# DLRM tower: a 26-by-26 Gram block, PSUM evacuation shared by two engines in the last supertile, and regrouped split-precision layer products

A Trainium2 kernel in raw Bass, reviewed for correctness before it was run.

## The reference

~~~python
import numpy as np
import jax
import jax.numpy as jnp
def _softmax(x, axis=-1):
    return jax.nn.softmax(x, axis=axis)
def _gelu(x):
    return jax.nn.gelu(x, approximate=True)
def _silu(x):
    return jax.nn.silu(x)
def _sigmoid(x):
    return jax.nn.sigmoid(x)
def _layernorm(x, axis=-1, eps=1e-05):
    m = jnp.mean(x, axis=axis, keepdims=True)
    v = jnp.var(x, axis=axis, keepdims=True)
    return (x - m) / jnp.sqrt(v + eps)
def _scatter_add(tgt, idx, src, axis=0):
    return tgt.at[idx].add(src)
def _segment_sum(src, seg, n):
    return jax.ops.segment_sum(src, seg, n)
kernel_name = 'mk_dlrm_tower_d1_rec_r8_695d39'
def setup_inputs(seed: int=0):
    np.random.seed(seed)
    _w = jnp.asarray
    def _rec_inputs():
        import jax
        import jax.numpy as jnp
        _tk = jax.random.key(seed)
        ids = jnp.stack([jax.random.randint(jax.random.fold_in(_tk, 200 + f), (2048,), 0, v, jnp.int32) for f, v in enumerate([1000, 1250, 1250, 1000, 12500, 125000, 1250, 12500, 1250, 1000, 1250, 12500, 1000, 12500, 12500, 12500, 1000, 12500, 12500, 1000, 1250, 1000, 1000, 1000, 1250, 1000])], axis=1)
        tbl_0 = 0.05 * jax.random.normal(jax.random.fold_in(_tk, 500 + 0), (1000, 128), jnp.float32)
        tbl_1 = 0.05 * jax.random.normal(jax.random.fold_in(_tk, 500 + 1), (1250, 128), jnp.float32)
        tbl_2 = 0.05 * jax.random.normal(jax.random.fold_in(_tk, 500 + 2), (1250, 128), jnp.float32)
        tbl_3 = 0.05 * jax.random.normal(jax.random.fold_in(_tk, 500 + 3), (1000, 128), jnp.float32)
        tbl_4 = 0.05 * jax.random.normal(jax.random.fold_in(_tk, 500 + 4), (12500, 128), jnp.float32)
        tbl_5 = 0.05 * jax.random.normal(jax.random.fold_in(_tk, 500 + 5), (125000, 128), jnp.float32)
        tbl_6 = 0.05 * jax.random.normal(jax.random.fold_in(_tk, 500 + 6), (1250, 128), jnp.float32)
        tbl_7 = 0.05 * jax.random.normal(jax.random.fold_in(_tk, 500 + 7), (12500, 128), jnp.float32)
        tbl_8 = 0.05 * jax.random.normal(jax.random.fold_in(_tk, 500 + 8), (1250, 128), jnp.float32)
        tbl_9 = 0.05 * jax.random.normal(jax.random.fold_in(_tk, 500 + 9), (1000, 128), jnp.float32)
        tbl_10 = 0.05 * jax.random.normal(jax.random.fold_in(_tk, 500 + 10), (1250, 128), jnp.float32)
        tbl_11 = 0.05 * jax.random.normal(jax.random.fold_in(_tk, 500 + 11), (12500, 128), jnp.float32)
        tbl_12 = 0.05 * jax.random.normal(jax.random.fold_in(_tk, 500 + 12), (1000, 128), jnp.float32)
        tbl_13 = 0.05 * jax.random.normal(jax.random.fold_in(_tk, 500 + 13), (12500, 128), jnp.float32)
        tbl_14 = 0.05 * jax.random.normal(jax.random.fold_in(_tk, 500 + 14), (12500, 128), jnp.float32)
        tbl_15 = 0.05 * jax.random.normal(jax.random.fold_in(_tk, 500 + 15), (12500, 128), jnp.float32)
        tbl_16 = 0.05 * jax.random.normal(jax.random.fold_in(_tk, 500 + 16), (1000, 128), jnp.float32)
        tbl_17 = 0.05 * jax.random.normal(jax.random.fold_in(_tk, 500 + 17), (12500, 128), jnp.float32)
        tbl_18 = 0.05 * jax.random.normal(jax.random.fold_in(_tk, 500 + 18), (12500, 128), jnp.float32)
        tbl_19 = 0.05 * jax.random.normal(jax.random.fold_in(_tk, 500 + 19), (1000, 128), jnp.float32)
        tbl_20 = 0.05 * jax.random.normal(jax.random.fold_in(_tk, 500 + 20), (1250, 128), jnp.float32)
        tbl_21 = 0.05 * jax.random.normal(jax.random.fold_in(_tk, 500 + 21), (1000, 128), jnp.float32)
        tbl_22 = 0.05 * jax.random.normal(jax.random.fold_in(_tk, 500 + 22), (1000, 128), jnp.float32)
        tbl_23 = 0.05 * jax.random.normal(jax.random.fold_in(_tk, 500 + 23), (1000, 128), jnp.float32)
        tbl_24 = 0.05 * jax.random.normal(jax.random.fold_in(_tk, 500 + 24), (1250, 128), jnp.float32)
        tbl_25 = 0.05 * jax.random.normal(jax.random.fold_in(_tk, 500 + 25), (1000, 128), jnp.float32)
        _rk = jax.random.fold_in(_tk, 7)
        r_dense_features = -0.000520686 + 1.00062 * jax.random.normal(jax.random.fold_in(_rk, 101), (2048, 128), jnp.float32)
        W_top1 = 0.0405887 * jax.random.normal(jax.random.fold_in(_tk, 801), (607, 512), jnp.float32)
        W_top2 = 0.0441942 * jax.random.normal(jax.random.fold_in(_tk, 802), (512, 256), jnp.float32)
        W_top3 = 0.0625 * jax.random.normal(jax.random.fold_in(_tk, 803), (256, 1), jnp.float32)
        b_top1 = jnp.zeros((512,), jnp.float32)
        b_top2 = jnp.zeros((256,), jnp.float32)
        return (r_dense_features, ids, tbl_0, tbl_1, tbl_2, tbl_3, tbl_4, tbl_5, tbl_6, tbl_7, tbl_8, tbl_9, tbl_10, tbl_11, tbl_12, tbl_13, tbl_14, tbl_15, tbl_16, tbl_17, tbl_18, tbl_19, tbl_20, tbl_21, tbl_22, tbl_23, tbl_24, tbl_25, W_top1, b_top1, W_top2, b_top2, W_top3)
    r_dense_features, ids, tbl_0, tbl_1, tbl_2, tbl_3, tbl_4, tbl_5, tbl_6, tbl_7, tbl_8, tbl_9, tbl_10, tbl_11, tbl_12, tbl_13, tbl_14, tbl_15, tbl_16, tbl_17, tbl_18, tbl_19, tbl_20, tbl_21, tbl_22, tbl_23, tbl_24, tbl_25, W_top1, b_top1, W_top2, b_top2, W_top3 = _rec_inputs()
    def _L0_rec_setup():
        import jax, jax.numpy as jnp
        import numpy as np
        F = 26
        B, D = (2048, 128)
        _IU0, _IU1 = np.triu_indices(F + 1, k=1)
        _IU0 = jnp.asarray(_IU0)
        _IU1 = jnp.asarray(_IU1)
        key = jax.random.key(seed)
        k1, k2 = jax.random.split(key)
        dense_features = jax.random.normal(k1, (B, D), dtype=jnp.float32)
        sparse_features = jax.random.normal(k2, (B, F, D), dtype=jnp.float32)
        return {'dense_features': dense_features, 'sparse_features': sparse_features}
    _L0_rec_all = _L0_rec_setup()
    _L0_rec_in = {k: v for k, v in _L0_rec_all.items() if k in ()}
    del _L0_rec_all
    return {'r_dense_features': r_dense_features, 'ids': ids, 'tbl_0': tbl_0, 'tbl_1': tbl_1, 'tbl_2': tbl_2, 'tbl_3': tbl_3, 'tbl_4': tbl_4, 'tbl_5': tbl_5, 'tbl_6': tbl_6, 'tbl_7': tbl_7, 'tbl_8': tbl_8, 'tbl_9': tbl_9, 'tbl_10': tbl_10, 'tbl_11': tbl_11, 'tbl_12': tbl_12, 'tbl_13': tbl_13, 'tbl_14': tbl_14, 'tbl_15': tbl_15, 'tbl_16': tbl_16, 'tbl_17': tbl_17, 'tbl_18': tbl_18, 'tbl_19': tbl_19, 'tbl_20': tbl_20, 'tbl_21': tbl_21, 'tbl_22': tbl_22, 'tbl_23': tbl_23, 'tbl_24': tbl_24, 'tbl_25': tbl_25, 'W_top1': W_top1, 'b_top1': b_top1, 'W_top2': W_top2, 'b_top2': b_top2, 'W_top3': W_top3}
def reference(r_dense_features, ids, tbl_0, tbl_1, tbl_2, tbl_3, tbl_4, tbl_5, tbl_6, tbl_7, tbl_8, tbl_9, tbl_10, tbl_11, tbl_12, tbl_13, tbl_14, tbl_15, tbl_16, tbl_17, tbl_18, tbl_19, tbl_20, tbl_21, tbl_22, tbl_23, tbl_24, tbl_25, W_top1, b_top1, W_top2, b_top2, W_top3):
    import jax
    import jax.numpy as jnp
    def _L0_rec_ref(dense_features, sparse_features):
        import jax, jax.numpy as jnp
        import numpy as np
        F = 26
        B, D = (2048, 128)
        _IU0, _IU1 = np.triu_indices(F + 1, k=1)
        _IU0 = jnp.asarray(_IU0)
        _IU1 = jnp.asarray(_IU1)
        combined = jnp.concatenate([dense_features[:, None, :], sparse_features], axis=1)
        interactions = jnp.einsum('bfd,bgd->bfg', combined, combined)
        interactions_flat = interactions[:, _IU0, _IU1]
        return jnp.concatenate([dense_features, interactions_flat], axis=1)
    e = jnp.stack([tbl_0[ids[:, 0]], tbl_1[ids[:, 1]], tbl_2[ids[:, 2]], tbl_3[ids[:, 3]], tbl_4[ids[:, 4]], tbl_5[ids[:, 5]], tbl_6[ids[:, 6]], tbl_7[ids[:, 7]], tbl_8[ids[:, 8]], tbl_9[ids[:, 9]], tbl_10[ids[:, 10]], tbl_11[ids[:, 11]], tbl_12[ids[:, 12]], tbl_13[ids[:, 13]], tbl_14[ids[:, 14]], tbl_15[ids[:, 15]], tbl_16[ids[:, 16]], tbl_17[ids[:, 17]], tbl_18[ids[:, 18]], tbl_19[ids[:, 19]], tbl_20[ids[:, 20]], tbl_21[ids[:, 21]], tbl_22[ids[:, 22]], tbl_23[ids[:, 23]], tbl_24[ids[:, 24]], tbl_25[ids[:, 25]]], axis=1)
    z = _L0_rec_ref(r_dense_features, e)
    z = z.reshape(z.shape[0], -1)
    h = jnp.concatenate([z, r_dense_features], axis=1)
    h = jnp.maximum(h @ W_top1 + b_top1, 0.0)
    h = jnp.maximum(h @ W_top2 + b_top2, 0.0)
    y = h @ W_top3
    return y
_drawn_inputs = setup_inputs
def setup_inputs(seed=0):
    import zlib
    import numpy as np
    out = dict(_drawn_inputs(seed))
    spreads = {'b_top1': (0.0, 0.1), 'b_top2': (0.0, 0.1)}
    factors = {}
    for name, (base, spread) in spreads.items():
        noise = np.random.default_rng([zlib.crc32(name.encode()), seed]).standard_normal(out[name].shape)
        drawn = base * np.exp(spread * noise) if base else spread * noise
        out[name] = jnp.asarray(drawn.astype(out[name].dtype))
    for name, factor in factors.items():
        out[name] = (out[name] * factor).astype(out[name].dtype)
    return out
~~~

## The kernel before

This version passed the check below.

~~~python
from contextlib import ExitStack
import concourse.bass as bass
from concourse import mybir
BATCH, FIELDS, DIM = 2048, 26, 128
HOT = [0, 3, 9, 12, 16, 19, 21]
COLD = [f for f in range(FIELDS) if f not in HOT]
HOT_SIZE = 1000
HOT_CHUNKS = 8
HOT_ROWS = HOT_SIZE // HOT_CHUNKS
HOT_BUFFERS = 4
ROWS = FIELDS + 1
PLACES = [0] + [f + 1 for f in COLD] + [f + 1 for f in HOT]
COLD_SLOTS = 1 + len(COLD)
PADDED = 32
PAIRS = ROWS * (ROWS - 1) // 2
PAIR_CHUNKS = 3
CHUNK = PAIRS // PAIR_CHUNKS
SUPER = 256
SUPERS = BATCH // SUPER
HALVES = SUPER // 128
QUADS = 4
STATIONARY = (QUADS - 1) * PADDED + ROWS
GROUPS = SUPER // QUADS
GRAM_CHUNK = 8
GRAM_CHUNKS = GROUPS // GRAM_CHUNK
HALF_CHUNKS = GRAM_CHUNKS // HALVES
HIDDEN1, HIDDEN2 = 512, 256
N1, N2 = HIDDEN1 // 128, HIDDEN2 // 128
COLS_PER_BANK = 8
TURNS = (ROWS - 1 + COLS_PER_BANK - 1) // COLS_PER_BANK
HOT_BANKS = [list(range(k, min(k + 2, len(HOT)))) for k in range(0, len(HOT), 2)]
COLD_BANKS = [list(range(k, min(k + 4, COLD_SLOTS))) for k in range(0, COLD_SLOTS, 4)]
W2_SLOT = 12
N_HOT, N_COLD = len(HOT_BANKS), len(COLD_BANKS)
COLD_TURNS = HALVES * N_COLD
DVE_COLD = COLD_TURNS // 2
ACT_STORES = N_HOT + COLD_TURNS - DVE_COLD
X_BANKS = 2
COLD_PS = [3, 4, 2, 5, 6]
LAST_PS = [0, 1, 7, 3, 2]
TURN_PS = [2, 3, 4, 5]
def gathers_of(bank):
    return len([slot for slot in COLD_BANKS[bank] if slot > 0])
def columns_of(turn):
    return [c for c in range(turn * COLS_PER_BANK, (turn + 1) * COLS_PER_BANK) if c < ROWS - 1]
def pair_start(col):
    return col * (ROWS - 1) - col * (col - 1) // 2
def pair_order():
    order = []
    for p in range(ROWS):
        for q in range(p + 1, ROWS):
            low, high = sorted((PLACES[p], PLACES[q]))
            order.append(pair_start(low) + high - low - 1)
    return order
def build(nc, dense, ids, hot_ids, tables, w_dense, w_pairs, w_2, b1, b2, w_3, out):
    f32, f32r, i32 = mybir.dt.float32, mybir.dt.float32r, mybir.dt.int32
    ALU, ACT = mybir.AluOpType, mybir.ActivationFunctionType
    ctx = ExitStack()
    def sb(name, shape, dt=f32):
        return ctx.enter_context(nc.sbuf_tensor(name, shape, dt))
    def sem(name):
        return ctx.enter_context(nc.semaphore(name))
    with ctx:
        ident = sb("ident", [128, 128])
        row_number = sb("row_number", [128, HOT_CHUNKS])
        row_number_int = sb("row_number_int", [128, HOT_CHUNKS], i32)
        index = sb("index", [128, HALVES, len(COLD)], i32)
        cold_rows = sb("cold_rows", [128, HALVES, COLD_SLOTS, DIM])
        hot_index = sb("hot_index", [128, len(HOT), SUPER], i32)
        hot_hi = sb("hot_hi", [HOT_ROWS, len(HOT), HOT_CHUNKS, DIM], f32r)
        hot_lo = sb("hot_lo", [HOT_ROWS, len(HOT), HOT_CHUNKS, DIM], f32r)
        onehot = sb("onehot", [HOT_ROWS, HOT_BUFFERS, HOT_CHUNKS, SUPER], f32r)
        x = sb("x", [DIM, GROUPS, QUADS, PADDED])
        gram = sb("gram", [128, ROWS, GROUPS])
        dense_hi, dense_lo = sb("dense_hi", [DIM, SUPER], f32r), sb("dense_lo", [DIM, SUPER], f32r)
        pairs_hi = sb("pairs_hi", [CHUNK, PAIR_CHUNKS, SUPER], f32r)
        pairs_lo = sb("pairs_lo", [CHUNK, PAIR_CHUNKS, SUPER], f32r)
        hidden = sb("hidden", [128, (N1 + N2) * SUPER])
        h1_hi, h1_lo = sb("h1_hi", [128, N1, SUPER], f32r), sb("h1_lo", [128, N1, SUPER], f32r)
        wd_hi, wd_lo = sb("wd_hi", [DIM, HIDDEN1], f32r), sb("wd_lo", [DIM, HIDDEN1], f32r)
        wp_hi = sb("wp_hi", [CHUNK, PAIR_CHUNKS, HIDDEN1], f32r)
        wp_lo = sb("wp_lo", [CHUNK, PAIR_CHUNKS, HIDDEN1], f32r)
        w2_hi, w2_lo = sb("w2_hi", [128, N1, HIDDEN2], f32r), sb("w2_lo", [128, N1, HIDDEN2], f32r)
        w3_sb = sb("w3_sb", [128, N2])
        bias_1 = sb("bias_1", [128, N1])
        bias_2 = sb("bias_2", [128, N2])
        y = sb("y", [128, BATCH // 128])
        table_size = HOT_CHUNKS * DIM
        staged = x[0:HOT_ROWS].rearrange("p j s r -> p (j s r)").rearrange("p (t n) -> p t n", n=table_size)
        wd_staged = hidden[:, 0:2 * HIDDEN1].rearrange("p (t n) -> p t n", t=2)
        wp_staged = hidden[0:CHUNK, 0:PAIR_CHUNKS * HIDDEN1].rearrange("p (c n) -> p c n", c=PAIR_CHUNKS)
        w2_staged = cold_rows[:, HALVES - 1, W2_SLOT:W2_SLOT + N1 * HIDDEN2 // DIM, :]
        w2_staged = w2_staged.rearrange("p r d -> p (r d)").rearrange("p (c n) -> p c n", c=N1)
        pairs = hidden[0:GROUPS, 0:QUADS * PAIRS].rearrange("j (s k) -> j s k", s=QUADS)
        h1 = hidden[:, 0:N1 * SUPER].rearrange("p (n b) -> p n b", n=N1)
        h2 = hidden[:, N1 * SUPER:(N1 + N2) * SUPER].rearrange("p (n b) -> p n b", n=N2)
        ps = ctx.enter_context(nc.psum_tensor("ps", [128, 8, 512], f32))
        ps_m = ps[:, 2:4, :]
        ps_gram = ps[:, 4:8, :].rearrange("p k (q n) -> p (k q) n", n=128)
        ids_loaded = [sem(f"ids_loaded_{h}") for h in range(HALVES)]
        dense_loaded = [sem(f"dense_loaded_{h}") for h in range(HALVES)]
        hot_ids_loaded = sem("hot_ids_loaded")
        table_loaded = [sem(f"table_loaded_{t}") for t in range(len(HOT))]
        hi_ready, lo_ready = sem("hi_ready"), sem("lo_ready")
        gathered = [[sem(f"gathered_{h}_{b}") for b in range(N_COLD)] for h in range(HALVES)]
        small_weights_loaded = sem("small_weights_loaded")
        weights_staged = [sem(f"weights_staged_{k}") for k in range(3)]
        wd_summed = sem("wd_summed")
        weights_hi, weights_lo = sem("weights_hi"), sem("weights_lo")
        padding_cleared = sem("padding_cleared")
        cleared = sem("cleared")
        ident_ready = sem("ident_ready")
        numbered = sem("numbered")
        row_number_ready = sem("row_number_ready")
        onehot_ready = sem("onehot_ready")
        hot_read = sem("hot_read")
        cold_turned = sem("cold_turned")
        stored_act, stored_dve = sem("stored_act"), sem("stored_dve")
        dense_split = [sem("dense_split_act"), sem("dense_split_dve")]
        gram_ready = sem("gram_ready")
        gram_stored = sem("gram_stored")
        cols_turned = sem("cols_turned")
        cols_stored = [sem("cols_stored_act"), sem("cols_stored_dve")]
        pairs_turned = sem("pairs_turned")
        pairs_split = [sem("pairs_split_act"), sem("pairs_split_dve")]
        l1_ready, l2_ready, l3_ready = sem("l1_ready"), sem("l2_ready"), sem("l3_ready")
        h1_stored = sem("h1_stored")
        h1_split = [sem("h1_split_act"), sem("h1_split_dve")]
        h2_stored = sem("h2_stored")
        y_stored = sem("y_stored")
        y_sent = sem("y_sent")
        def cold_stored(m):
            return m // 2 + 1, (m + 1) // 2
        block = ctx.enter_context(nc.Block())
        @block.sync
        def _(sp):
            def load_ids(h, i):
                sp.dma_start(index[:, h, :], ids[:, h, bass.ds(i, 1), :].rearrange("p o f -> p (o f)")
                             ).then_inc(ids_loaded[h], 16)
            def load_dense(h, i):
                sp.dma_start(cold_rows[:, h, 0, :], dense[:, h, bass.ds(i, 1), :].rearrange("p o d -> p (o d)")
                             ).then_inc(dense_loaded[h], 16)
            def load_hot_ids(i):
                src = hot_ids[bass.ds(i, 1), :].rearrange("o n -> (o n)").partition_broadcast(128)
                sp.dma_start(hot_index[:, :, :].rearrange("p t b -> p (t b)"), src).then_inc(hot_ids_loaded, 16)
            load_ids(0, 0)
            for t in range(len(HOT)):
                sp.dma_start(staged[:, t, :], tables[HOT[t]].rearrange("(p c) d -> p (c d)", c=HOT_CHUNKS)
                             ).then_inc(table_loaded[t], 16)
                if t == 0:
                    load_hot_ids(0)
            load_ids(1, 0)
            load_dense(0, 0)
            load_dense(1, 0)
            for dst, src in ((w3_sb[:, :], w_3), (bias_1[:, :], b1), (bias_2[:, :], b2)):
                sp.dma_start(dst, src).then_inc(small_weights_loaded, 16)
            sp.dma_start(w2_staged, w_2).then_inc(weights_staged[0], 16)
            sp.dma_start(wd_staged, w_dense).then_inc(weights_staged[1], 16)
            def load_next(i, first):
                for h in range(HALVES):
                    for b in range(N_COLD):
                        sp.wait_ge(gathered[h][b], (i + 1) * gathers_of(b) * 16)
                    sp.nop(nofuse=True)
                    load_ids(h, i + 1)
                    if h == 0:
                        sp.wait_ge(onehot_ready, (i + 1) * len(HOT))
                        sp.nop(nofuse=True)
                        load_hot_ids(i + 1)
                    if first and h == 0:
                        sp.wait_ge(weights_lo, 2)
                        sp.dma_start(wp_staged, w_pairs).then_inc(weights_staged[2], 16)
                    sp.wait_ge(cold_turned, i * COLD_TURNS + h * N_COLD + 1)
                    sp.nop(nofuse=True)
                    load_dense(h, i + 1)
            load_next(0, True)
            with sp.Fori(1, SUPERS - 1) as i:
                load_next(i, False)
            sp.wait_ge(y_stored, SUPERS + 1)
            sp.dma_start(out, y[:, :]).then_inc(y_sent, 16)
            sp.wait_ge(y_sent, 16)
        @block.gpsimd
        def _(pool):
            pool.memset(ident[:, :], 0.0).then_inc(cleared, 1)
            pool.iota(row_number_int[:, :], pattern=[[1, HOT_CHUNKS]], base=0,
                      channel_multiplier=HOT_CHUNKS).then_inc(numbered, 1)
            pool.wait_ge(cleared, 1)
            pool.affine_select(out=ident[:, :], in_=ident[:, :], compare_op=ALU.not_equal, fill=1.0,
                               base=0, pattern=[[-1, 128]], channel_multiplier=1).then_inc(ident_ready, 1)
            def gather(i, first):
                for h in range(HALVES):
                    pool.wait_ge(ids_loaded[h], (i + 1) * 16)
                    pool.nop(nofuse=True)
                    for b in range(N_COLD):
                        if first and h == HALVES - 1 and b == W2_SLOT // 4:
                            pool.wait_ge(weights_lo, 1)
                            pool.nop(nofuse=True)
                        if not first:
                            pool.wait_ge(cold_turned, i * COLD_TURNS + (h * N_COLD + b + 1 - COLD_TURNS))
                            pool.nop(nofuse=True)
                        for slot in COLD_BANKS[b]:
                            if slot > 0:
                                pool.indirect_dma_start(
                                    cold_rows[:, h, slot, :], None, tables[COLD[slot - 1]],
                                    bass.IndirectOffsetOnAxis(ap=index[:, h, slot - 1:slot], axis=0),
                                ).then_inc(gathered[h][b], 16)
            gather(0, True)
            with pool.Fori(1, SUPERS) as i:
                gather(i, False)
        def cold_bank(m, last):
            return (LAST_PS if last and m >= N_COLD else COLD_PS)[m % N_COLD]
        def cold_store(m, last):
            h, b = divmod(m, N_COLD)
            slots = COLD_BANKS[b]
            src = ps[:, cold_bank(m, last), 0:len(slots) * 128].rearrange("d (r b) -> d r b", b=128)
            js = slice(h * GROUPS // HALVES, (h + 1) * GROUPS // HALVES)
            return x[:, js, :, slots[0]:slots[-1] + 1].rearrange("d j s r -> d r (j s)"), src
        def hot_store(a):
            n, first = len(HOT_BANKS[a]), COLD_SLOTS + HOT_BANKS[a][0]
            src = ps[:, a % X_BANKS, 0:n * SUPER].rearrange("d (r b) -> d r b", b=SUPER)
            return x[:, :, :, first:first + n].rearrange("d j s r -> d r (j s)"), src
        def gram_copy(c, s):
            at = (c % 2) * GRAM_CHUNK
            src = ps_gram[PADDED * s:PADDED * s + ROWS, at:at + GRAM_CHUNK, s * ROWS:(s + 1) * ROWS]
            dst = gram[PADDED * s:PADDED * s + ROWS, :, c * GRAM_CHUNK:(c + 1) * GRAM_CHUNK]
            return dst.rearrange("g f j -> g j f"), src
        def store_columns(engine, copy, i, t, odd):
            engine.wait_ge(cols_turned, i * TURNS + t + 1)
            for k, f in enumerate(columns_of(t)):
                if k % 2 == odd:
                    n = ROWS - 1 - f
                    at = odd * GROUPS
                    src = ps[at:at + GROUPS, TURN_PS[t], (k // 2) * 128:(k // 2 + 1) * 128]
                    src = src.rearrange("j (s g) -> j s g", s=QUADS)
                    done = copy(pairs[:, :, pair_start(f):pair_start(f) + n], src[:, :, f + 1:ROWS])
            return done
        dense_x = x[:, :, :, 0:1].rearrange("d j s r -> d (j s r)")
        def l1_out(n, last):
            banks = ps[:, 0:2, :] if last else ps_m
            return banks[:, n // 2, (n % 2) * SUPER:(n % 2 + 1) * SUPER]
        def turned_pairs(part, dst):
            chunks = [0, 1] if part == 0 else [2]
            src = ps_m[0:CHUNK, part, 0:len(chunks) * SUPER].rearrange("p (c s j) -> p c s j", c=len(chunks), s=QUADS)
            return dst[:, chunks[0]:chunks[-1] + 1, :].rearrange("p c (j s) -> p c s j", s=QUADS), src
        weights = ((w2_staged, w2_hi, w2_lo), (wd_staged[:, 0, :], wd_hi, wd_lo), (wp_staged, wp_hi, wp_lo))
        @block.scalar
        def _(act):
            def store_hot(i, a):
                act.wait_ge(hot_read, i * len(HOT) + min(2 * a + 2, len(HOT)))
                act.activation(*hot_store(a), ACT.Copy).then_inc(stored_act, 1)
            def copy(dst, src):
                return act.activation(dst, src, ACT.Copy)
            def supertile(i, first, last):
                def hot(a):
                    if not last:
                        store_hot(i + 1, a)
                def store_cold(h):
                    for m in range(h * N_COLD, (h + 1) * N_COLD):
                        if m % 2 == 0:
                            act.wait_ge(cold_turned, i * COLD_TURNS + m + 1)
                            act.activation(*cold_store(m, last), ACT.Copy).then_inc(stored_act, 1)
                store_cold(0)
                if first:
                    split_high(1)
                    for a in range(HOT_BUFFERS // 2, N_HOT):
                        store_hot(0, a)
                for h in range(HALVES):
                    if h == (0 if last else 1):
                        store_cold(1)
                    if h == HALVES - 1:
                        own, others = cold_stored(h * N_COLD)
                        act.wait_ge(stored_act, i * ACT_STORES + N_HOT + own)
                        act.wait_ge(stored_dve, i * DVE_COLD + others)
                        act.activation(dense_hi[:, :], dense_x, ACT.Copy).then_inc(dense_split[0], 1)
                    for c in range(h * HALF_CHUNKS, (h + 1) * HALF_CHUNKS):
                        act.wait_ge(gram_ready, i * GRAM_CHUNKS + c + 1)
                        for s in range(QUADS):
                            done = act.activation(*gram_copy(c, s), ACT.Copy)
                        done.then_inc(gram_stored, 1)
                    if first and h == 0:
                        split_high(2)
                hot(0)
                if first:
                    act.wait_ge(weights_lo, len(weights))
                for t in range(TURNS):
                    store_columns(act, copy, i, t, 1).then_inc(cols_stored[0], 1)
                hot(1)
                for part in range(2):
                    act.wait_ge(pairs_turned, i * 2 + part + 1)
                    act.activation(*turned_pairs(part, pairs_hi), ACT.Copy).then_inc(pairs_split[0], 1)
                for n in range(N1):
                    if n % 2 == 0:
                        act.wait_ge(l1_ready, i * 2 + n // 2 + 1)
                    act.activation(h1_hi[:, n, :], l1_out(n, last), ACT.Relu, bias=bias_1[:, n:n + 1]).then_inc(h1_split[0], 1)
                for m in range(N2):
                    act.wait_ge(l2_ready, i * 2 + m + 1)
                    done = act.activation(h2[:, m, :], ps_m[:, m, 0:SUPER], ACT.Relu, bias=bias_2[:, m:m + 1])
                done.then_inc(h2_stored, 1)
                hot(2)
                act.wait_ge(l3_ready, i + 1)
                act.activation(y[:, bass.ds(i * HALVES, HALVES)], ps_m[:, 0, 0:HALVES],
                               ACT.Copy).then_inc(y_stored, 1)
                hot(3)
            def split_high(k):
                staged_w, hi, _ = weights[k]
                if k == 1:
                    act.wait_ge(wd_summed, 1)
                else:
                    act.wait_ge(weights_staged[k], 16)
                act.activation(hi[:], staged_w, ACT.Copy).then_inc(weights_hi, 1)
            act.memzero(y[:, :]).then_inc(y_stored, 1)
            for t in range(len(HOT)):
                act.wait_ge(table_loaded[t], 16)
                act.activation(hot_hi[:, t].rearrange("p c d -> p (c d)"), staged[:, t, :],
                               ACT.Copy).then_inc(hi_ready, 1)
            split_high(0)
            act.wait_ge(lo_ready, len(HOT))
            act.memzero(x[:, :, :, ROWS:PADDED]).then_inc(padding_cleared, 1)
            for a in range(HOT_BUFFERS // 2):
                store_hot(0, a)
            act.wait_ge(small_weights_loaded, 3 * 16)
            supertile(0, True, False)
            with act.Fori(1, SUPERS - 1) as i:
                supertile(i, False, False)
            supertile(SUPERS - 1, False, True)
        @block.vector
        def _(dve):
            def split_low(t):
                dve.wait_ge(hi_ready, t + 1)
                dve.tensor_tensor(hot_lo[:, t].rearrange("p c d -> p (c d)"), staged[:, t, :],
                                  hot_hi[:, t].rearrange("p c d -> p (c d)").bitcast(f32),
                                  ALU.subtract).then_inc(lo_ready, 1)
            def split_low_weights(k):
                staged_w, hi, lo = weights[k]
                dve.wait_ge(weights_hi, k + 1)
                dve.tensor_tensor(lo[:], staged_w, hi[:].bitcast(f32), ALU.subtract).then_inc(weights_lo, 1)
            def make_onehot(i, t, first):
                if t >= HOT_BUFFERS:
                    dve.wait_ge(hot_read, i * len(HOT) + t - HOT_BUFFERS + 1)
                elif not first:
                    last_user = max(u for u in range(len(HOT)) if u % HOT_BUFFERS == t)
                    dve.wait_ge(hot_read, (i - 1) * len(HOT) + last_user + 1)
                for c in range(HOT_CHUNKS):
                    done = dve.tensor_scalar(onehot[:, t % HOT_BUFFERS, c, :], hot_index[0:HOT_ROWS, t, :],
                                             row_number[0:HOT_ROWS, c:c + 1], None, ALU.is_equal)
                done.then_inc(onehot_ready, 1)
            def supertile(i, first, last):
                def onehots(*ts):
                    if not last:
                        for t in ts:
                            make_onehot(i + 1, t, False)
                def next_ids():
                    if not last:
                        dve.wait_ge(hot_ids_loaded, (i + 2) * 16)
                if not first:
                    next_ids()
                    onehots(0)
                for h in range(HALVES):
                    for m in range(h * N_COLD, (h + 1) * N_COLD):
                        if m % 2:
                            dve.wait_ge(cold_turned, i * COLD_TURNS + m + 1)
                            dve.tensor_copy(*cold_store(m, last)).then_inc(stored_dve, 1)
                    if first and h == 0:
                        dve.wait_ge(weights_staged[1], 16)
                        dve.tensor_tensor(wd_staged[:, 0, :], wd_staged[:, 0, :], wd_staged[:, 1, :],
                                          ALU.add).then_inc(wd_summed, 1)
                        for t in range(HOT_BUFFERS, len(HOT)):
                            make_onehot(0, t, True)
                        split_low_weights(0)
                        split_low_weights(1)
                        next_ids()
                        onehots(0, 1, 2)
                    elif h == 0:
                        onehots(1, 2, 3)
                dve.wait_ge(dense_split[0], i + 1)
                dve.tensor_tensor(dense_lo[:, :], dense_x, dense_hi[:, :].bitcast(f32),
                                  ALU.subtract).then_inc(dense_split[1], 1)
                if first:
                    split_low_weights(2)
                    onehots(3)
                onehots(4, 5)
                if first:
                    dve.wait_ge(weights_lo, len(weights))
                for t in range(TURNS):
                    store_columns(dve, dve.tensor_copy, i, t, 0).then_inc(cols_stored[1], 1)
                for part in range(2):
                    dve.wait_ge(pairs_split[0], i * 2 + part + 1)
                    chunks = slice(0, 2) if part == 0 else slice(2, 3)
                    for c in range(PAIR_CHUNKS)[chunks]:
                        at = (c % 2) * SUPER
                        src = ps_m[0:CHUNK, part, at:at + SUPER].rearrange("p (s j) -> p s j", s=QUADS)
                        hi, lo = (v[:, c, :].rearrange("p (j s) -> p s j", s=QUADS) for v in (pairs_hi, pairs_lo))
                        done = dve.tensor_tensor(lo, src, hi.bitcast(f32), ALU.subtract)
                    done.then_inc(pairs_split[1], 1)
                onehots(*range(6, len(HOT)))
                for n in range(N1):
                    if n % 2 == 0:
                        dve.wait_ge(h1_split[0], i * N1 + n + 2)
                    done = dve.tensor_scalar(h1[:, n, :], l1_out(n, last), bias_1[:, n:n + 1], 0.0, ALU.add, ALU.max)
                    if n % 2:
                        done.then_inc(h1_stored, 1)
                        dve.wait_ge(h1_stored, i * 2 + n // 2 + 1)
                        dve.tensor_tensor(h1_lo[:, n - 1:n + 1, :], h1[:, n - 1:n + 1, :],
                                          h1_hi[:, n - 1:n + 1, :].bitcast(f32),
                                          ALU.subtract).then_inc(h1_split[1], 1)
            dve.memset(gram[:, :, :], 0.0).then_inc(padding_cleared, 1)
            dve.wait_ge(numbered, 1)
            dve.tensor_copy(row_number[:, :], row_number_int[:, :]).then_inc(row_number_ready, 1)
            dve.wait_ge(row_number_ready, 1)
            for t in range(len(HOT)):
                split_low(t)
                if t == 0:
                    dve.wait_ge(hot_ids_loaded, 16)
                if t < HOT_BUFFERS:
                    make_onehot(0, t, True)
            dve.wait_ge(lo_ready, len(HOT))
            dve.wait_ge(small_weights_loaded, 3 * 16)
            supertile(0, True, False)
            with dve.Fori(1, SUPERS - 1) as i:
                supertile(i, False, False)
            supertile(SUPERS - 1, False, True)
        @block.tensor
        def _(pe):
            def read_hot(i, t, first):
                if t % 2 == 0:
                    if t // 2 >= X_BANKS:
                        pe.wait_ge(stored_act, i * ACT_STORES + t // 2 - X_BANKS + 1)
                    elif not first:
                        last_user = max(a for a in range(N_HOT) if a % X_BANKS == t // 2)
                        pe.wait_ge(stored_act, (i - 1) * ACT_STORES + last_user + 1)
                if first:
                    pe.wait_ge(lo_ready, t + 1)
                pe.wait_ge(onehot_ready, i * len(HOT) + t + 1)
                o = ps[:, (t // 2) % X_BANKS, (t % 2) * SUPER:(t % 2 + 1) * SUPER]
                for c in range(HOT_CHUNKS):
                    for part in (hot_hi, hot_lo):
                        done = pe.matmul(o, part[:, t, c, :], onehot[:, t % HOT_BUFFERS, c, :],
                                         start=c == 0 and part is hot_hi,
                                         stop=c == HOT_CHUNKS - 1 and part is hot_lo)
                done.then_inc(hot_read, 1)
            def split_products(o, terms, lo_split, lo_count, hi_split=None, hi_count=None):
                products = [(w, z) for w_hi, w_lo, z, _ in terms for w, z in ((w_hi, z), (w_lo, z))]
                products += [(w_hi, z_lo) for w_hi, _, _, z_lo in terms]
                for k, (w, z) in enumerate(products):
                    if k == 2 and hi_split is not None:
                        pe.wait_ge(hi_split, hi_count)
                    if k == 2 * len(terms) and lo_split is not None:
                        pe.wait_ge(lo_split, lo_count)
                    done = pe.matmul(o, w, z, start=k == 0, stop=k == len(products) - 1)
                return done
            def supertile(i, first, last):
                def hot(*ts):
                    if not last:
                        for t in ts:
                            read_hot(i + 1, t, False)
                def turn_cold(h):
                    for b in range(N_COLD):
                        bank = cold_bank(h * N_COLD + b, last)
                        if h == 0 and bank == 2:
                            pe.wait_ge(y_stored, i + 1)
                        if h == 1 and not last and bank in (4, 6):
                            pe.wait_ge(gram_stored, i * GRAM_CHUNKS + HALF_CHUNKS - (bank == 4))
                        if h == 1 and last and b == 0:
                            pe.wait_ge(stored_act, i * ACT_STORES + N_HOT)
                        if h == 1 and last and bank == 3:
                            act_count, dve_count = cold_stored(N_COLD - 1)
                            pe.wait_ge(stored_act, i * ACT_STORES + N_HOT + act_count)
                            pe.wait_ge(stored_dve, i * DVE_COLD + dve_count)
                        if b == 0:
                            pe.wait_ge(dense_loaded[h], (i + 1) * 16)
                        pe.wait_ge(gathered[h][b], (i + 1) * gathers_of(b) * 16)
                        for k, slot in enumerate(COLD_BANKS[b]):
                            done = pe.transpose(ps[:, bank, k * 128:(k + 1) * 128], cold_rows[:, h, slot, :],
                                                ident[:, :])
                        done.then_inc(cold_turned, 1)
                def cold_in_x(h):
                    act_count, dve_count = cold_stored((h + 1) * N_COLD - 1)
                    pe.wait_ge(stored_act, i * ACT_STORES + N_HOT + act_count)
                    pe.wait_ge(stored_dve, i * DVE_COLD + dve_count)
                turn_cold(0)
                if first:
                    for t in range(HOT_BUFFERS, len(HOT)):
                        read_hot(0, t, True)
                for h in range(HALVES):
                    if h == (0 if last else 1):
                        turn_cold(1)
                    if not (first and h == 0):
                        hot(h)
                    if first:
                        pe.wait_ge(padding_cleared, 2)
                    cold_in_x(h)
                    for c in range(h * HALF_CHUNKS, (h + 1) * HALF_CHUNKS):
                        if last and c == 1:
                            cold_in_x(1)
                        if c % HALF_CHUNKS >= 2 or (last and h == 1):
                            pe.wait_ge(gram_stored, i * GRAM_CHUNKS + c - 1)
                        for q in range(GRAM_CHUNK):
                            j = c * GRAM_CHUNK + q
                            done = pe.matmul(ps_gram[0:STATIONARY, (c % 2) * GRAM_CHUNK + q, 0:QUADS * ROWS],
                                             x[:, j, :, :].rearrange("d s r -> d (s r)")[:, 0:STATIONARY],
                                             x[:, j, :, 0:ROWS], start=True, stop=True)
                        done.then_inc(gram_ready, 1)
                    if first and h == 0:
                        hot(0)
                hot(2)
                pe.wait_ge(gram_stored, (i + 1) * GRAM_CHUNKS)
                pe.nop(nofuse=True)
                for t in range(TURNS):
                    for k, f in enumerate(columns_of(t)[::2]):
                        done = pe.transpose(ps[:, TURN_PS[t], k * 128:(k + 1) * 128],
                                            gram[:, f:f + 2, :].rearrange("q f j -> q (f j)"), ident[:, :])
                    done.then_inc(cols_turned, 1)
                hot(3)
                pe.wait_ge(cols_stored[0], (i + 1) * TURNS)
                pe.wait_ge(cols_stored[1], (i + 1) * TURNS)
                pe.nop(nofuse=True)
                for c in range(PAIR_CHUNKS):
                    for s in range(QUADS):
                        at = (c % 2) * SUPER + s * GROUPS
                        done = pe.transpose(ps_m[0:CHUNK, c // 2, at:at + GROUPS],
                                            pairs[:, s, c * CHUNK:(c + 1) * CHUNK], ident[0:GROUPS, 0:GROUPS])
                    if c >= 1:
                        done.then_inc(pairs_turned, 1)
                hot(4)
                pe.wait_ge(weights_lo, len(weights))
                pe.wait_ge(dense_split[1], i + 1)
                if not last:
                    pe.wait_ge(pairs_split[0], (i + 1) * 2)
                    pe.wait_ge(pairs_split[1], (i + 1) * 2)
                for n in range(N1):
                    w = slice(n * 128, (n + 1) * 128)
                    terms = [(wd_hi[:, w], wd_lo[:, w], dense_hi[:, :], dense_lo[:, :])]
                    terms += [(wp_hi[:, c, w], wp_lo[:, c, w], pairs_hi[:, c, :], pairs_lo[:, c, :])
                              for c in range(PAIR_CHUNKS)]
                    if last and n == 0:
                        done = split_products(l1_out(n, last), terms, pairs_split[1], (i + 1) * 2,
                                              pairs_split[0], (i + 1) * 2)
                    else:
                        done = split_products(l1_out(n, last), terms, None, None)
                    if n % 2:
                        done.then_inc(l1_ready, 1)
                hot(5)
                pe.wait_ge(h1_split[0], (i + 1) * N1)
                pe.wait_ge(h1_stored, i * 2 + 1)
                for m in range(N2):
                    if m == 1:
                        pe.wait_ge(h1_stored, (i + 1) * 2)
                    w = slice(m * 128, (m + 1) * 128)
                    done = split_products(ps_m[:, m, 0:SUPER], [
                        (w2_hi[:, n, w], w2_lo[:, n, w], h1_hi[:, n, :], h1_lo[:, n, :]) for n in range(N1)],
                        h1_split[1] if m == 0 else None, (i + 1) * 2)
                    done.then_inc(l2_ready, 1)
                hot(*range(6, len(HOT)))
                pe.wait_ge(h2_stored, i + 1)
                for half in range(HALVES):
                    for m in range(N2):
                        done = pe.matmul(ps_m[:, 0, half:half + 1], h2[:, m, half * 128:(half + 1) * 128],
                                         w3_sb[:, m:m + 1], start=m == 0, stop=m == N2 - 1)
                done.then_inc(l3_ready, 1)
            for t in range(HOT_BUFFERS):
                read_hot(0, t, True)
            pe.wait_ge(ident_ready, 1)
            supertile(0, True, False)
            with pe.Fori(1, SUPERS - 1) as i:
                supertile(i, False, False)
            supertile(SUPERS - 1, False, True)
def kernel(**inputs):
    import numpy as np
    import concourse.bacc as bacc
    from concourse.bass_utils import run_bass_kernel_spmd
    nc = bacc.Bacc("TRN2", target_bir_lowering=False, num_devices=1)
    arrays = {}
    def given(name, array):
        a = np.ascontiguousarray(array)
        arrays[name] = a
        return nc.dram_tensor(name, a.shape, mybir.dt.from_np(a.dtype), kind="ExternalInput").ap()
    def on_partitions(array, p):
        a = np.asarray(array)
        return a.reshape(-1, p, a.shape[-1]).transpose(1, 0, 2)
    all_ids = np.asarray(inputs["ids"])
    dense = given("dense_dram", np.asarray(inputs["r_dense_features"])
                  .reshape(SUPERS, HALVES, 128, DIM).transpose(2, 1, 0, 3))
    ids = given("ids_dram", all_ids[:, COLD].reshape(SUPERS, HALVES, 128, len(COLD)).transpose(2, 1, 0, 3))
    hot_ids = given("hot_ids_dram", all_ids[:, HOT].reshape(SUPERS, SUPER, len(HOT))
                    .transpose(0, 2, 1).reshape(SUPERS, -1))
    tables = [given(f"tbl_{f}_dram", inputs[f"tbl_{f}"]) for f in range(FIELDS)]
    w1 = np.asarray(inputs["W_top1"])
    w_dense = given("w_dense_dram", on_partitions(np.concatenate([w1[:DIM], w1[DIM + PAIRS:]]), DIM))
    w_pairs = given("w_pairs_dram", on_partitions(w1[DIM:DIM + PAIRS][pair_order()], CHUNK))
    w_2 = given("w_2_dram", on_partitions(inputs["W_top2"], 128))
    w_3 = given("w_3_dram", np.asarray(inputs["W_top3"]).reshape(N2, 128).T)
    b1 = given("b1_dram", np.asarray(inputs["b_top1"]).reshape(N1, 128).T)
    b2 = given("b2_dram", np.asarray(inputs["b_top2"]).reshape(N2, 128).T)
    out = nc.dram_tensor("y_dram", (128, BATCH // 128), mybir.dt.float32, kind="ExternalOutput").ap()
    build(nc, dense, ids, hot_ids, tables, w_dense, w_pairs, w_2, b1, b2, w_3, out)
    result = run_bass_kernel_spmd(nc, [arrays], core_ids=[0])
    return result.results[0]["y_dram"].T.reshape(BATCH, 1)
~~~

## The change

The change drops the Gram row and column that no pair needs: the stationary side takes rows 1 to 26, the moving side rows 0 to 25, so every block shrinks from 27 to 26. In the last supertile VectorE has no one-hot work for a next supertile, so it takes half of the Gram evacuation from ScalarE, tracked by the new semaphore `gram_stored_dve`. The split products are divided into a high and a low phase, so that TensorE can start layer 2 on the first halves of `h1_hi` while the `h1_lo` parts are still being made. In the first supertile the dense-weight preparation moves behind the one-hot and hot-row work.

~~~diff
--- before.py
+++ after.py
@@ -18,9 +18,10 @@
 SUPER = 256
 SUPERS = BATCH // SUPER
 HALVES = SUPER // 128
 QUADS = 4
-STATIONARY = (QUADS - 1) * PADDED + ROWS
+SIDE = ROWS - 1
+STATIONARY = (QUADS - 1) * PADDED + SIDE
 GROUPS = SUPER // QUADS
 GRAM_CHUNK = 8
 GRAM_CHUNKS = GROUPS // GRAM_CHUNK
 HALF_CHUNKS = GRAM_CHUNKS // HALVES
@@ -70,9 +71,9 @@
         hot_hi = sb("hot_hi", [HOT_ROWS, len(HOT), HOT_CHUNKS, DIM], f32r)
         hot_lo = sb("hot_lo", [HOT_ROWS, len(HOT), HOT_CHUNKS, DIM], f32r)
         onehot = sb("onehot", [HOT_ROWS, HOT_BUFFERS, HOT_CHUNKS, SUPER], f32r)
         x = sb("x", [DIM, GROUPS, QUADS, PADDED])
-        gram = sb("gram", [128, ROWS, GROUPS])
+        gram = sb("gram", [128, SIDE, GROUPS])
         dense_hi, dense_lo = sb("dense_hi", [DIM, SUPER], f32r), sb("dense_lo", [DIM, SUPER], f32r)
         pairs_hi = sb("pairs_hi", [CHUNK, PAIR_CHUNKS, SUPER], f32r)
         pairs_lo = sb("pairs_lo", [CHUNK, PAIR_CHUNKS, SUPER], f32r)
         hidden = sb("hidden", [128, (N1 + N2) * SUPER])
@@ -118,8 +119,9 @@
         stored_act, stored_dve = sem("stored_act"), sem("stored_dve")
         dense_split = [sem("dense_split_act"), sem("dense_split_dve")]
         gram_ready = sem("gram_ready")
         gram_stored = sem("gram_stored")
+        gram_stored_dve = sem("gram_stored_dve")
         cols_turned = sem("cols_turned")
         cols_stored = [sem("cols_stored_act"), sem("cols_stored_dve")]
         pairs_turned = sem("pairs_turned")
         pairs_split = [sem("pairs_split_act"), sem("pairs_split_dve")]
@@ -219,10 +221,10 @@
             src = ps[:, a % X_BANKS, 0:n * SUPER].rearrange("d (r b) -> d r b", b=SUPER)
             return x[:, :, :, first:first + n].rearrange("d j s r -> d r (j s)"), src
         def gram_copy(c, s):
             at = (c % 2) * GRAM_CHUNK
-            src = ps_gram[PADDED * s:PADDED * s + ROWS, at:at + GRAM_CHUNK, s * ROWS:(s + 1) * ROWS]
-            dst = gram[PADDED * s:PADDED * s + ROWS, :, c * GRAM_CHUNK:(c + 1) * GRAM_CHUNK]
+            src = ps_gram[PADDED * s:PADDED * s + SIDE, at:at + GRAM_CHUNK, s * SIDE:(s + 1) * SIDE]
+            dst = gram[PADDED * s:PADDED * s + SIDE, :, c * GRAM_CHUNK:(c + 1) * GRAM_CHUNK]
             return dst.rearrange("g f j -> g j f"), src
         def store_columns(engine, copy, i, t, odd):
             engine.wait_ge(cols_turned, i * TURNS + t + 1)
             for k, f in enumerate(columns_of(t)):
@@ -230,9 +232,9 @@
                     n = ROWS - 1 - f
                     at = odd * GROUPS
                     src = ps[at:at + GROUPS, TURN_PS[t], (k // 2) * 128:(k // 2 + 1) * 128]
                     src = src.rearrange("j (s g) -> j s g", s=QUADS)
-                    done = copy(pairs[:, :, pair_start(f):pair_start(f) + n], src[:, :, f + 1:ROWS])
+                    done = copy(pairs[:, :, pair_start(f):pair_start(f) + n], src[:, :, f:SIDE])
             return done
         dense_x = x[:, :, :, 0:1].rearrange("d j s r -> d (j s r)")
         def l1_out(n, last):
             banks = ps[:, 0:2, :] if last else ps_m
@@ -259,11 +261,11 @@
                             act.wait_ge(cold_turned, i * COLD_TURNS + m + 1)
                             act.activation(*cold_store(m, last), ACT.Copy).then_inc(stored_act, 1)
                 store_cold(0)
                 if first:
-                    split_high(1)
                     for a in range(HOT_BUFFERS // 2, N_HOT):
                         store_hot(0, a)
+                    split_high(1)
                 for h in range(HALVES):
                     if h == (0 if last else 1):
                         store_cold(1)
                     if h == HALVES - 1:
@@ -272,9 +274,9 @@
                         act.wait_ge(stored_dve, i * DVE_COLD + others)
                         act.activation(dense_hi[:, :], dense_x, ACT.Copy).then_inc(dense_split[0], 1)
                     for c in range(h * HALF_CHUNKS, (h + 1) * HALF_CHUNKS):
                         act.wait_ge(gram_ready, i * GRAM_CHUNKS + c + 1)
-                        for s in range(QUADS):
+                        for s in range(QUADS // 2 if last else QUADS):
                             done = act.activation(*gram_copy(c, s), ACT.Copy)
                         done.then_inc(gram_stored, 1)
                     if first and h == 0:
                         split_high(2)
@@ -359,13 +361,13 @@
                         if m % 2:
                             dve.wait_ge(cold_turned, i * COLD_TURNS + m + 1)
                             dve.tensor_copy(*cold_store(m, last)).then_inc(stored_dve, 1)
                     if first and h == 0:
+                        for t in range(HOT_BUFFERS, len(HOT)):
+                            make_onehot(0, t, True)
                         dve.wait_ge(weights_staged[1], 16)
                         dve.tensor_tensor(wd_staged[:, 0, :], wd_staged[:, 0, :], wd_staged[:, 1, :],
                                           ALU.add).then_inc(wd_summed, 1)
-                        for t in range(HOT_BUFFERS, len(HOT)):
-                            make_onehot(0, t, True)
                         split_low_weights(0)
                         split_low_weights(1)
                         next_ids()
                         onehots(0, 1, 2)
@@ -377,8 +379,14 @@
                 if first:
                     split_low_weights(2)
                     onehots(3)
                 onehots(4, 5)
+                if last:
+                    for c in range(GRAM_CHUNKS):
+                        dve.wait_ge(gram_ready, i * GRAM_CHUNKS + c + 1)
+                        for s in range(QUADS // 2, QUADS):
+                            done = dve.tensor_copy(*gram_copy(c, s))
+                        done.then_inc(gram_stored_dve, 1)
                 if first:
                     dve.wait_ge(weights_lo, len(weights))
                 for t in range(TURNS):
                     store_columns(dve, dve.tensor_copy, i, t, 0).then_inc(cols_stored[1], 1)
@@ -436,17 +444,15 @@
                         done = pe.matmul(o, part[:, t, c, :], onehot[:, t % HOT_BUFFERS, c, :],
                                          start=c == 0 and part is hot_hi,
                                          stop=c == HOT_CHUNKS - 1 and part is hot_lo)
                 done.then_inc(hot_read, 1)
-            def split_products(o, terms, lo_split, lo_count, hi_split=None, hi_count=None):
-                products = [(w, z) for w_hi, w_lo, z, _ in terms for w, z in ((w_hi, z), (w_lo, z))]
-                products += [(w_hi, z_lo) for w_hi, _, _, z_lo in terms]
-                for k, (w, z) in enumerate(products):
-                    if k == 2 and hi_split is not None:
-                        pe.wait_ge(hi_split, hi_count)
-                    if k == 2 * len(terms) and lo_split is not None:
-                        pe.wait_ge(lo_split, lo_count)
-                    done = pe.matmul(o, w, z, start=k == 0, stop=k == len(products) - 1)
+            def high_products(o, terms, start):
+                for k, (w_hi, w_lo, z, _) in enumerate(terms):
+                    pe.matmul(o, w_hi, z, start=start and k == 0, stop=False)
+                    pe.matmul(o, w_lo, z, start=False, stop=False)
+            def low_products(o, terms):
+                for k, (w_hi, _, _, z_lo) in enumerate(terms):
+                    done = pe.matmul(o, w_hi, z_lo, start=False, stop=k == len(terms) - 1)
                 return done
             def supertile(i, first, last):
                 def hot(*ts):
                     if not last:
@@ -492,18 +498,22 @@
                         if last and c == 1:
                             cold_in_x(1)
                         if c % HALF_CHUNKS >= 2 or (last and h == 1):
                             pe.wait_ge(gram_stored, i * GRAM_CHUNKS + c - 1)
+                            if last:
+                                pe.wait_ge(gram_stored_dve, c - 1)
                         for q in range(GRAM_CHUNK):
                             j = c * GRAM_CHUNK + q
-                            done = pe.matmul(ps_gram[0:STATIONARY, (c % 2) * GRAM_CHUNK + q, 0:QUADS * ROWS],
-                                             x[:, j, :, :].rearrange("d s r -> d (s r)")[:, 0:STATIONARY],
-                                             x[:, j, :, 0:ROWS], start=True, stop=True)
+                            done = pe.matmul(ps_gram[0:STATIONARY, (c % 2) * GRAM_CHUNK + q, 0:QUADS * SIDE],
+                                             x[:, j, :, :].rearrange("d s r -> d (s r)")[:, 1:1 + STATIONARY],
+                                             x[:, j, :, 0:SIDE], start=True, stop=True)
                         done.then_inc(gram_ready, 1)
                     if first and h == 0:
                         hot(0)
                 hot(2)
                 pe.wait_ge(gram_stored, (i + 1) * GRAM_CHUNKS)
+                if last:
+                    pe.wait_ge(gram_stored_dve, GRAM_CHUNKS)
                 pe.nop(nofuse=True)
                 for t in range(TURNS):
                     for k, f in enumerate(columns_of(t)[::2]):
                         done = pe.transpose(ps[:, TURN_PS[t], k * 128:(k + 1) * 128],
@@ -530,26 +540,33 @@
                     w = slice(n * 128, (n + 1) * 128)
                     terms = [(wd_hi[:, w], wd_lo[:, w], dense_hi[:, :], dense_lo[:, :])]
                     terms += [(wp_hi[:, c, w], wp_lo[:, c, w], pairs_hi[:, c, :], pairs_lo[:, c, :])
                               for c in range(PAIR_CHUNKS)]
+                    o = l1_out(n, last)
+                    high_products(o, terms[:1], True)
                     if last and n == 0:
-                        done = split_products(l1_out(n, last), terms, pairs_split[1], (i + 1) * 2,
-                                              pairs_split[0], (i + 1) * 2)
-                    else:
-                        done = split_products(l1_out(n, last), terms, None, None)
+                        pe.wait_ge(pairs_split[0], (i + 1) * 2)
+                    high_products(o, terms[1:], False)
+                    if last and n == 0:
+                        pe.wait_ge(pairs_split[1], (i + 1) * 2)
+                    done = low_products(o, terms)
                     if n % 2:
                         done.then_inc(l1_ready, 1)
                 hot(5)
+                terms = [[(w2_hi[:, n, m * 128:(m + 1) * 128], w2_lo[:, n, m * 128:(m + 1) * 128],
+                           h1_hi[:, n, :], h1_lo[:, n, :]) for n in range(N1)] for m in range(N2)]
+                pe.wait_ge(h1_split[0], i * N1 + 2)
+                if not last:
+                    pe.wait_ge(h1_stored, i * 2 + 1)
+                high_products(ps_m[:, 0, 0:SUPER], terms[0][:2], True)
                 pe.wait_ge(h1_split[0], (i + 1) * N1)
-                pe.wait_ge(h1_stored, i * 2 + 1)
+                high_products(ps_m[:, 0, 0:SUPER], terms[0][2:], False)
+                if not last:
+                    pe.wait_ge(h1_stored, (i + 1) * 2)
+                high_products(ps_m[:, 1, 0:SUPER], terms[1], True)
+                pe.wait_ge(h1_split[1], (i + 1) * 2)
                 for m in range(N2):
-                    if m == 1:
-                        pe.wait_ge(h1_stored, (i + 1) * 2)
-                    w = slice(m * 128, (m + 1) * 128)
-                    done = split_products(ps_m[:, m, 0:SUPER], [
-                        (w2_hi[:, n, w], w2_lo[:, n, w], h1_hi[:, n, :], h1_lo[:, n, :]) for n in range(N1)],
-                        h1_split[1] if m == 0 else None, (i + 1) * 2)
-                    done.then_inc(l2_ready, 1)
+                    low_products(ps_m[:, m, 0:SUPER], terms[m]).then_inc(l2_ready, 1)
                 hot(*range(6, len(HOT)))
                 pe.wait_ge(h2_stored, i + 1)
                 for half in range(HALVES):
                     for m in range(N2):
~~~

## The check

The check is the build for the chip, then a run in the instruction-level simulator with its race detector on. The run must end, and the outputs must be finite and agree with the reference within bounds. The ways it can end:

A. it passes
B. a data race: two accesses to the same memory (SBUF, PSUM or DRAM) that nothing orders, a PSUM bank conflict among them
C. a semaphore race: a wait that different increments can meet, or an increment or clear that is not ordered with a wait and can change what the wait sees
D. deadlock or hang: instructions wait on each other for ever, whether the build finds the cycle, the simulator stops, or the run times out
E. NaN or inf turns up in an output or on the way
F. wrong values: finite, but they differ from the reference by more than the check allows
G. a read of memory that was never written or still holds another tile's data, or an access out of bounds
H. the build refuses the kernel: no space, an operand or instruction that the hardware rules do not allow, or a check of the builder such as low-precision accumulation
I. the chip stops the program with an error

## The review, before the run

**Gram indexing.** With `SIDE = 26`, `STATIONARY` is 3*32+26 = 122. The slice `[:, 1:1 + STATIONARY]` puts row g+1 of quad s on partition 32s+g, and the last element is flat 122 = row 26 of quad 3. The moving side supplies rows 0..25, so `gram[32s+g, f, j]` is the product of row g+1 with row f.

`src[:, :, f:SIDE]` then holds rows f+1..26, which is 26-f values and equals `n`. The last transpose takes `gram[:, 24:26, :]`, in bounds. Partitions 32s+26..31 of `gram` keep their memset zeros. The padding of `x` that the stationary operand crosses is still cleared, and `padding_cleared` is waited for. Safe.

**Shared PSUM evacuation.** ScalarE reads partitions from 0 and 32, VectorE from 64 and 96, of one bank. The Trainium skill's PSUM page allows different quadrants of a bank at once. `store_columns` already did this in the passing version. Safe as an access pattern.

**Layer 1.** The dense high products come first. For `last and n == 0`, the `pairs_split[0]` and `pairs_split[1]` waits sit before the pair and low products. Each group starts once and ends before its bank neighbour starts. Safe.

**Layer 2.** Bank 2 is overwritten after `h1_split[0] >= 4i+2` and `h1_stored >= 2i+1`; bank 3 after `4i+4` and `2i+2`. In the last supertile layer 1 sits in banks 0 and 1, so the omitted `h1_stored` waits are not needed. Low products wait for `h1_split[1] >= 2(i+1)`, two increments per supertile. The two open groups are in different banks. Safe.

**First-supertile reorder.** `make_onehot` 4..6 needs `hot_read` 1..3, which come from reads issued before `supertile(0, ...)`. `split_high(1)` still follows `wd_summed`, and `split_low_weights(1)` still waits for it. No cycle.

**Last supertile, i = 7: the place that deserves the least trust.** The Gram chunks alternate between banks 4,5 and 6,7, so chunk 2 must wait until both engines have emptied chunk 0. The trace by engine is:

- TensorE does chunks 0 and 1 without a `gram_stored` or `gram_stored_dve` wait, bringing `gram_ready` to 58. At c = 2 it runs `pe.wait_ge(gram_stored, ...)` for 57, then `pe.wait_ge(gram_stored_dve, c - 1)`, that is 1.
- VectorE makes its first `gram_stored_dve` increment in the new `if last:` loop. That loop stands after `dve.wait_ge(dense_split[0], i + 1)`, which needs 8. Supertiles 0..6 give only 7.
- ScalarE gives the eighth `dense_split[0]` under `if h == HALVES - 1:`, that is at h = 1. Its h = 0 pass must first evacuate chunks 0..3. At c = 2 it waits for `gram_ready >= 59`.
- `gram_ready` reaches 59 only when TensorE finishes chunk 2.

TensorE waits on VectorE, VectorE on ScalarE, and ScalarE on TensorE. No other instruction increments any of the three semaphores. Engine queues run in program order, so VectorE cannot reach its copies early.

The cold stores do not break this. VectorE finishes m = 5, 7, 9 and ScalarE finishes `store_cold(1)`, yet `dense_hi` is still behind ScalarE's h = 0 chunk loop.

In the old version ScalarE evacuated every chunk itself, so VectorE's wait on `dense_split[0]` held nothing that TensorE needed here. The cycle is new and independent of timing. `dense_hi` before the chunk loop, or the VectorE copies of chunks 0..3 before the `dense_split[0]` wait, would remove it.

**Anything earlier.** Supertiles 0..6 never touch `gram_stored_dve`, and no unordered access, bad shape or unwritten read was found in them. The run should reach the last supertile and stop at its third Gram chunk.

Chances: A 2%, B 2%, C 1%, D 92%, E 0%, F 1%, G 1%, H 1%, I 0%.

Forecast: D

## The result

The version deadlocked.

~~~text
DeadlockException: Deadlock detected!
simulate(): machine quiescent with 53 timeline(s) still parked — deadlock:
  core 0 I-1209: parked on SemWait { wait: SyncWait { sync_type: semaphore, id: 141, ant_name: Some("dense_split_act"), wait_mode: sem_ge_imm, wait_value: Some(8), wait_reg: None }, receive_overhead_ns: 7 }
  core 0 I-1211: parked on DeviceAcquire { device: Engine { engine: DVE, component: WAIT_STAGE }, role: OTHER, parts: DeviceParts { mask: 65535, mode: 0 } }
  core 0 I-1212: parked on DeviceAcquire { device: Engine { engine: DVE, component: WAIT_STAGE }, role: OTHER, parts: DeviceParts { mask: 65535, mode: 0 } }
  core 0 I-1214: parked on DeviceAcquire { device: Engine { engine: DVE, component: WAIT_STAGE }, role: OTHER, parts: DeviceParts { mask: 65535, mode: 0 } }
  core 0 I-1215: parked on DeviceAcquire { device: Engine { engine: DVE, component: WAIT_STAGE }, role: OTHER, parts: DeviceParts { mask: 65535, mode: 0 } }
  core 0 I-1217: parked on DeviceAcquire { device: Engine { engine: DVE, component: WAIT_STAGE }, role: OTHER, parts: DeviceParts { mask: 65535, mode: 0 } }
  core 0 I-1218: parked on DeviceAcquire { device: Engine { engine: DVE, component: WAIT_STAGE }, role: OTHER, parts: DeviceParts { mask: 65535, mode: 0 } }
  core 0 I-1220: parked on DeviceAcquire { device: Engine { engine: DVE, component: WAIT_STAGE }, role: OTHER, parts: DeviceParts { mask: 65535, mode: 0 } }
  core 0 I-1221: parked on DeviceAcquire { device: Engine { engine: DVE, component: WAIT_STAGE }, role: OTHER, parts: DeviceParts { mask: 65535, mode: 0 } }
  core 0 I-1227: parked on DeviceAcquire { device: Engine { engine: DVE, component: ISSUE_QUEUE }, role: OTHER, parts: DeviceParts { mask: 65535, mode: 0 } }
  core 0 I-163: parked on SemWait { wait: SyncWait { sync_type: semaphore, id: 159, ant_name: Some("y_stored"), wait_mode: sem_ge_imm, wait_value: Some(9), wait_reg: None }, receive_overhead_ns: 0 }
  core 0 I-2292: parked on DeviceAcquire { device: Engine { engine: PE, component: WAIT_STAGE }, role: OTHER, parts: DeviceParts { mask: 65535, mode: 0 } }
  core 0 I-2292: parked on SemWait { wait: SyncWait { sync_type: semaphore, id: 145, ant_name: Some("gram_stored_dve"), wait_mode: sem_ge_imm, wait_value: Some(1), wait_reg: None }, receive_overhead_ns: 29 }
  core 0 I-2293: parked on DeviceAcquire { device: Engine { engine: PE, component: WAIT_STAGE }, role: OTHER, parts: DeviceParts { mask: 65535, mode: 0 } }
  core 0 I-2294: parked on DeviceAcquire { device: Engine { engine: PE, comp
~~~

## The repair

A later version passed the same check. Against the failing version:

~~~diff
--- before.py
+++ after.py
@@ -268,8 +268,7 @@
                 for h in range(HALVES):
                     if h == (0 if last else 1):
                         store_cold(1)
-                    if h == HALVES - 1:
-                        own, others = cold_stored(h * N_COLD)
+                        own, others = cold_stored(N_COLD)
                         act.wait_ge(stored_act, i * ACT_STORES + N_HOT + own)
                         act.wait_ge(stored_dve, i * DVE_COLD + others)
                         act.activation(dense_hi[:, :], dense_x, ACT.Copy).then_inc(dense_split[0], 1)
~~~

## Why

**The lines.** The fault lies in the last supertile, `supertile(SUPERS - 1, False, True)`, with i = 7 and `GRAM_CHUNKS` = 8. Three engine streams matter, each in code order.

- **TensorE** issues Gram chunks 0 and 1 after waits for the cold stores, but without waiting on `gram_stored` or `gram_stored_dve`. Before the matmuls of chunk 2 it reaches `pe.wait_ge(gram_stored, i * GRAM_CHUNKS + c - 1)`, value 57, and then the new `pe.wait_ge(gram_stored_dve, c - 1)`, value 1. The increment that brings `gram_ready` to 59 comes after those matmuls.
- **VectorE** stores its cold banks of both halves. It then reaches `dve.wait_ge(dense_split[0], i + 1)`, value 8. The new `if last:` loop, the only place that increments `gram_stored_dve`, comes after that wait.
- **ScalarE** in the h = 0 pass runs `store_cold(1)` and then the chunk loop for c = 0..3. At c = 2 it waits for `gram_ready` >= 59. The activation that writes `dense_hi` and gives the eighth `dense_split[0]` stands under `if h == HALVES - 1:`, so it comes after that whole loop.

**The cycle.** TensorE waits for VectorE's first `gram_stored_dve`. VectorE waits for ScalarE's eighth `dense_split[0]`; supertiles 0 to 6 gave seven. ScalarE waits for TensorE's 59th `gram_ready`; TensorE has given 7 * 8 + 2 = 58. No other instruction increments these semaphores, so no timing can break the circle.

**The message.** Two sides of it are printed. One wait is on `dense_split_act` with value 8, which only VectorE waits for, and VectorE's later instructions queue behind it in the `DVE` wait stage and issue queue. The other is I-2292 on `gram_stored_dve` with value 1. Only chunk 2 of the last supertile asks for 1, since chunk 3 asks for 2, so TensorE had already passed the wait for 57. The wait on `y_stored` for 9 is the sync engine's final wait before the output DMA. It is a consequence: ScalarE had given 1 + 7 = 8.

**Why the earlier version ran.** The placement of `dense_hi` and VectorE's wait were the same there. ScalarE copied all four quadrants of every chunk, so nothing behind VectorE's wait was needed for Gram chunk 2. Moving two quadrants to VectorE, behind that wait, closed the circle.

**The repair.** It deletes `if h == HALVES - 1:` and leaves the `dense_hi` block under `if h == (0 if last else 1):`, straight after `store_cold(1)`. In the last supertile `dense_hi` is now made before the first chunk loop. VectorE passes its wait, copies chunk 0 and gives the first `gram_stored_dve`, which lets TensorE do chunk 2. This removes one edge of the cycle and is a cure.

The operands are ready at the new place. `dense_x` needs slot 0 of both halves, which is cold bank m = 0 and m = 5. The waits keep their counts: `cold_stored(N_COLD)` equals the old `cold_stored(h * N_COLD)` at h = 1, three ScalarE stores and three VectorE stores. TensorE's `turn_cold(1)` for the last supertile precedes the Gram chunks and needs none of them, so no new cycle arises.

In the other supertiles the condition is h = 1 as before, so the instruction order there does not change. Rewriting the argument as `N_COLD` changes no value. Nothing else differs, so the 26-wide Gram block, the regrouped products and the first-supertile reorder all stood in the run that passed.

**Not settled.** The printed log stops before any ScalarE entry. The wait for 59 follows from the code, not from a printed line.

## On a chip

It would hang on a chip too: the three waits depend only on each engine's program order and can never be met. This rests on the code, and on the Trainium skill's "Debugging Trainium Hangs", which gives an unsatisfiable set of semaphore waits as a cause of kernel hangs; no chip run is shown.

## The review in hindsight

The forecast and the mechanism were both right. The deciding step was to ask not only whether `gram_stored_dve` is incremented often enough but where its first increment stands: "That loop stands after `dve.wait_ge(dense_split[0], i + 1)`, which needs 8." From there the review followed the eighth increment to ScalarE's h = 1 pass, and from there to `gram_ready >= 59`, which closed the circle. The log confirms the values 8 and 1.

The first of its two remedies, `dense_hi` before the chunk loop, is what the passing repair does. The second, VectorE's copies of chunks 0..3 ahead of the wait, is not run. The areas it called safe were left untouched by the repair, and the repaired version passed.

## What to carry to other kernels

When work moves from one engine to another, list every wait that stands ahead of it in the new engine's stream, and follow each one back to its producer. Matching totals of increments and waits do not show that the run can proceed: here every count was right, but the first increment sat behind a wait whose producer needed that same increment. Trace the special trips, such as a last iteration with its own order, separately, and look at the first reuse of a double buffer, where such a circle can close.
